# A change to a kernel

A Trainium2 kernel in raw Bass for eight cores. Each change is traced through the code before it is run; then its result is given, and at the end why.

## The inputs

From the reference program:

~~~python
kernel_name = 'mk_sandwich_d2_jaxref_1024_98ed29'
~~~

The reference program's inputs, by name, type and shape, before any split over the cores:

~~~text
L0_attn_x: float32 [16, 2048, 1024]
L0_attn_wq: float32 [1024, 256]
L0_attn_bq: float32 [256]
L0_attn_wqc: float32 [256, 896]
L0_attn_bqc: float32 [896]
L0_attn_wqr: float32 [1024, 128]
L0_attn_bqr: float32 [128]
L0_attn_wkv: float32 [1024, 256]
L0_attn_bkv: float32 [256]
L0_attn_wkr: float32 [1024, 128]
L0_attn_bkr: float32 [128]
L0_attn_wkc: float32 [256, 896]
L0_attn_bkc: float32 [896]
L0_attn_wv: float32 [256, 1024]
L0_attn_bv: float32 [1024]
L0_attn_wo: float32 [1024, 1024]
L0_attn_bo: float32 [1024]
L0_ffn_W_fc: float32 [4096, 1024]
L0_ffn_ln_w: float32 [4096]
L0_ffn_ln_b: float32 [4096]
L0_ffn_W_proj: float32 [1024, 4096]
L1_attn_w_qkv: float32 [1024, 3072]
L1_attn_w_out: float32 [1024, 1024]
L1_attn_b_out: float32 [1024]
L1_attn_mask_logits: float32 [33]
L1_ffn_q_node_w: float32 [15, 1024]
L1_ffn_q_node_b: float32 [15]
L1_ffn_q_w1: float32 [16, 1024, 64]
L1_ffn_q_b1: float32 [16, 64]
L1_ffn_q_w2: float32 [16, 64, 1024]
L1_ffn_q_b2: float32 [16, 1024]
L1_ffn_k_node_w: float32 [15, 1024]
L1_ffn_k_node_b: float32 [15]
L1_ffn_k_w1: float32 [16, 1024, 64]
L1_ffn_k_b1: float32 [16, 64]
L1_ffn_k_w2: float32 [16, 64, 1024]
L1_ffn_k_b2: float32 [16, 1024]
L1_ffn_v_node_w: float32 [15, 1024]
L1_ffn_v_node_b: float32 [15]
L1_ffn_v_w1: float32 [16, 1024, 64]
L1_ffn_v_b1: float32 [16, 64]
L1_ffn_v_w2: float32 [16, 64, 1024]
L1_ffn_v_b2: float32 [16, 1024]
~~~

## The kernel

This version passes the check below. Parts that the changes do not touch are left out, as marked.

~~~python
import math
import numpy as np
from contextlib import ExitStack
import concourse.bass as bass
import concourse.mybir as mybir
from concourse.bass_utils import run_bass_kernel_spmd
F32 = mybir.dt.float32
BF16 = mybir.dt.bfloat16
AF = mybir.ActivationFunctionType
ALU = mybir.AluOpType
AX = mybir.AxisListType
P = 128
S = 2048
D = 1024
NT = 16
NQB = 4
NSEQ = 2
# ... lines 18 to 22 left out
MXC = 112
XT_KB, K_KB, V_KB, Q_KB, WO_KB = 0, 32, 64, 97, 129
STG_KB, PT_KB, QZ_KB, POST_KB = 145, 153, 159, 179
TRI_KB, E16_KB, ONEROW_KB, MX_KB = 191, 191.25, 191.53125, 191.78125
EC_KB, SUM_KB, REC_KB, ROW_KB, G_KB, NW_KB = 192, 194, 196, 197, 199, 203
ONES_KB = 205.5
ARENA_KB = 206
class Queue:
# ... lines 31 to 36 left out
    def put(self, fn, after=(), signal=True, landing=None):
# ... lines 38 to 42 left out
        for name, tok in most.items():
# ... lines 44 to 56 left out
    def run(self, e):
        for fn, waits, inc in self.items:
            last = None
            if waits and self.attach and fn is not None:
# ... lines 61 to 85 left out
        self.idx = idx
        self.free = []
        self.ready = 0.0
class Side:
    def __init__(self):
        self.gens = []
    def add(self, gen):
        self.gens.append(gen)
    def step(self, n=1):
        for _ in range(n):
            for _ in range(len(self.gens)):
# ... lines 97 to 102 left out
                if waits is not True:
                    break
class Ctx:
    def __init__(self, nc, stack):
# ... lines 107 to 112 left out
        self.gp = Queue(sem("gp"), True)
        self.sp = Queue(sem("sp"), True)
        self.nland = 0
        self.arena = stack.enter_context(
            nc.sbuf_tensor("arena", [P, int(ARENA_KB * 512)], BF16))
# ... lines 118 to 121 left out
        self.bank = [Bank(i) for i in range(8)]
        self.side = Side()
# ... lines 124 to 130 left out
    def bf(self, kb, n, p0=0, p1=P):
        o = int(round(kb * 512))
        return self.arena[p0:p1, o:o + n]
    def f32(self, kb, n, p0=0, p1=P):
        o = int(round(kb * 512))
        return self.arena[p0:p1, o:o + 2 * n].bitcast(F32)
# ... lines 137 to 145 left out
    def ps(self, b, n=1):
        return self.pall[:, b * 512:(b + n) * 512]
    def psbf(self, b):
        return self.pall[:, b * 512:(b + 1) * 512].bitcast(BF16)
    def mm(self, out, lhsT, rhs, start, stop, after=(), signal=False):
        return self.pe.put(lambda e: e.matmul(out, lhsT, rhs, start=start, stop=stop),
                           after, signal)
    def tr(self, out, in_, ident, after=(), signal=False):
# ... lines 154 to 157 left out
    def activ(self, out, in_, func, bias=0.0, scale=1.0, after=()):
        return self.act.put(
            lambda e: e.activation(out, in_, func, bias=bias, scale=scale), after)
    def tt(self, q, out, a, b, op, after=()):
        return q.put(lambda e: e.tensor_tensor(out, a, b, op), after)
    def ts(self, q, out, a, s1, s2, op0, op1=None, after=(), accum=None):
        if op1 is None:
            return q.put(lambda e: e.tensor_scalar(out, a, s1, None, op0,
                                                   accum_out=accum), after)
        return q.put(lambda e: e.tensor_scalar(out, a, s1, s2, op0, op1,
                                               accum_out=accum), after)
    def stt(self, q, out, a, s, b, op0, op1, after=()):
        return q.put(lambda e: e.scalar_tensor_tensor(out, a, s, b, op0, op1), after)
    def copy(self, q, out, in_, after=()):
        return q.put(lambda e: e.tensor_copy(out, in_), after)
    def red(self, out, in_, op, after=(), absval=None):
        return self.dve.put(
            lambda e: e.tensor_reduce(out, in_, AX.X, op, apply_absolute_value=absval),
            after)
    def memset(self, q, ap, v, after=()):
        return q.put(lambda e: e.memset(ap, v), after)
    def dmat(self, out, in_, landing, after=()):
        return self.sp.put(lambda e: e.dma_start_transpose(out, in_), after,
                           landing=landing)
    def dma(self, out, in_, landing, after=(), q=None):
        return (q or self.sp).put(lambda e: e.dma_start(out=out, in_=in_), after,
                                  landing=landing)
    def tick(self, dt, ns=1, nb=0):
# ... lines 186 to 204 left out
    def take(self, n=1, first=False):
        while True:
            ready = [b for b in self.xpool if b.ready <= self.now]
            if len(ready) >= n and (first or not self.want):
                break
            self.want = self.want or first
            yield True
        if first:
            self.want = False
        ready.sort(key=lambda b: b.idx)
        got = ready[:n]
        for b in got:
            self.xpool.remove(b)
        return got
    def give(self, banks, tok, lag):
        for b in banks:
            b.free = [tok]
            b.ready = self.now + lag
            self.xpool.append(b)
def v3(ap, a, b):
    return ap.rearrange("p (a b) -> p a b", a=a)
def dims(ap, shape):
    return bass.AP(ap.tensor, ap.offset, [list(ap.ap[0])] + shape)
def host_prep(inp):
# ... lines 229 to 259 left out
    nb = np.zeros((80, 1), np.float32)
    for i, t in enumerate(("q", "k", "v")):
        nw[:, 32 * i:32 * i + 15] = np.asarray(inp[f"L1_ffn_{t}_node_w"]).T
        nb[32 * i:32 * i + 15, 0] = np.asarray(inp[f"L1_ffn_{t}_node_b"])
        nb[32 * i + 15, 0] = 1.0
# ... lines 265 to 268 left out
        b2 = np.zeros((MXC, 1024), np.float32)
# ... lines 270 to 272 left out
    d["l1f_nb"] = nb
    return d
def host_consts():
# ... lines 276 to 284 left out
    sn = np.sin(emb).T.copy()
# ... lines 286 to 306 left out
    mx = np.zeros((16, 16), np.float32)
    for leaf in range(16):
        mx[15, leaf] = -4.0
        cur = 0
        for lev in range(4):
            bit = (leaf >> (3 - lev)) & 1
            if bit:
                mx[cur, leaf] += 1.0
            else:
                mx[cur, leaf] -= 1.0
                mx[15, leaf] += 1.0
            cur = 2 * cur + 1 + bit
    mh = np.zeros((3, 80, 1024), np.float32)
    mxx = np.zeros((80, MXC), np.float32)
    mxx[15, 48:] = -4.0
    for i in range(3):
        mh[i, 32 * i:32 * i + 16] = np.repeat(mx, 64, axis=1) * BIG
        mxx[32 * i:32 * i + 16, 16 * i:16 * i + 16] = mx
    c["c_mh"] = mh
    c["c_mx"] = mxx
    return c
INPUTS = {
    "x_in": (NSEQ, S, D), "c_ident": (P, P), "c_cos": (P, S), "c_sin": (P, S),
    "c_tri": (P, P), "c_e16": (P, 142), "c_ec": (P, 1024), "c_dftc": (33, 128),
    "c_dfts": (33, 128), "c_dftk": (33, 1), "c_mh": (3, 80, 1024), "c_mx": (80, MXC),
# ... lines 332 to 340 left out
for _t in "qkv":
    INPUTS[f"l1f_{_t}_w1"] = (1024, 1024)
    INPUTS[f"l1f_{_t}_w2"] = (1024, 1024)
    INPUTS[f"l1f_{_t}_b1"] = (P, 8)
    INPUTS[f"l1f_{_t}_b2"] = (MXC, 1024)
CAST = ["l1f_v_w1", "l1f_v_w2", "l1f_k_w1", "l1f_k_w2",
        "l1f_q_w1", "l1f_q_w2"]
def declare(nc, k):
    d = {}
    for n, shape in INPUTS.items():
        d[n] = nc.dram_tensor(n, list(shape), F32, kind="ExternalInput").ap()
    inner = lambda n, shape, dt: nc.dram_tensor(n, shape, dt, kind="Internal").ap()
    d["z"] = inner("z_scr", [NSEQ, S, D], F32)
    d["wfc"] = inner("wfc_scr", [8, P, 8 * 512], BF16)
# ... lines 355 to 360 stand in the diff
    k.d = d
def emit_consts(k):
    d = k.d
    k.tri = k.bf(TRI_KB, 128)
    k.e16 = k.bf(E16_KB, 142)
    k.onerow = k.bf(ONEROW_KB, 128)
    k.mx = k.bf(MX_KB, MXC, 0, 80)
    k.ec = k.bf(EC_KB, 1024)
    k.rec = k.bf(REC_KB, 512)
    k.brow = k.bf(ROW_KB, 1024)
    k.ones = k.f32(ONES_KB, 128)
    k.onesb = dims(k.bf(ONES_KB, 256)[:, 1:2], [[2, 128]])
    k.i16 = k.col(16)
    k.epsneg = k.col(1)
    k.half = k.col(1)
    z = k.memset(k.gp, k.onerow, 0.0)
    t = [k.memset(k.gp, k.ones, 1.0), k.memset(k.gp, k.epsneg, -0.5),
         k.memset(k.gp, k.half, 0.5), k.memset(k.gp, k.rec, 0.0),
         k.memset(k.gp, k.brow, 0.0),
         k.memset(k.gp, k.onerow[0:1, :], 1.0, [z])]
    k.t_ones = t[-1]
    k.bias = {}
    for n in ("l0_bq", "l0_bkv", "l0_bqc", "l0_bkc", "l0_bqr", "l0_bkr",
              "l1f_q_b1", "l1f_k_b1", "l1f_v_b1", "l0f_lnw"):
        k.bias[n] = k.col(INPUTS[n][1])
    k.nb = k.col(1)[0:80, :]
    k.cnegs = [[k.col(1) for _ in range(NT)] for _ in range(NSEQ)]
    k.scr = [dict(st=k.col(12), ag=k.col(2), ve=k.col(1), rs=k.col(1)) for _ in range(NSCR)]
    k.nscr = 0
    k.xr = [k.f32(POST_KB + 4 * i, 1024) for i in range(2)]
    k.xrl = [k.landing() for _ in range(2)]
    k.xst = [k.landing() for _ in range(2)]
    k.xrfree = [[], []]
    k.xnb = [k.bf(POST_KB + 8 + 2 * i, 1024) for i in range(2)]
# ... lines 395 to 398 left out
    k.XT = v3(k.bf(XT_KB, 8 * S), 8, S)
    k.K = v3(k.bf(K_KB, 8 * S), 8, S)
    k.Q = v3(k.bf(Q_KB, 8 * S), 8, S)
    k.V = k.bf(V_KB, 16 * 1040)
    k.WO = v3(k.bf(WO_KB, 8 * 1024), 8, 1024)
# ... lines 404 to 406 left out
    k.zone = {}
    k.want = False
def emit_late_consts(k):
    d = k.d
    k.t_const = [k.dma(ap, d[n], k.landing()) for n, ap in k.bias.items()]
    k.t_const.append(k.dma(k.nb, d["l1f_nb"], k.landing()))
    k.t_i16 = k.dma(k.i16[0:16, :], d["c_ident"][0:16, 0:16], k.landing())
    k.t_ec = k.dma(k.ec, d["c_ec"], k.landing(), q=k.gp)
    k.t_tri = [k.dma(k.tri, d["c_tri"], k.landing(), q=k.gp),
               k.dma(k.e16, d["c_e16"], k.landing(), q=k.gp)]
    k.t_mx = k.dma(k.mx, d["c_mx"], k.landing(), q=k.gp)
def land(k, name):
    if name not in k.l:
        k.l[name] = k.landing()
    return k.l[name]
def tile_rows(t):
    return slice(t * P, (t + 1) * P)
def load_resid(k, src, t, after):
# ... lines 425 to 429 left out
    tok = k.dma(k.xr[i], src[tile_rows(t), :], k.xrl[i], [after, k.xrfree[i]])
    return i, tok
def emit_stats(k, halves, after, scale=None):
# ... lines 433 to 437 left out
    if scale is None:
        e_ = k.ts(k.dve, s["ve"], s["ag"][:, 1:2], EPS, None, ALU.add, after=c)
    else:
        f = k.ts(k.dve, s["ve"], s["ag"][:, 1:2], scale, scale, ALU.mult, ALU.mult,
                 after=c)
        e_ = k.ts(k.dve, s["ve"], s["ve"], EPS, None, ALU.add, after=f)
    r = k.tt(k.gp, s["rs"], s["ve"], k.epsneg, ALU.pow, after=[e_, k.t_ones])
    return s, c, r
def emit_norm_tile(k, src, src_tok, t, xt_free, xout, lo=None):
    s, c, r = emit_stats(k, (src[:, 0:512], src[:, 512:1024]), src_tok)
# ... lines 448 to 451 left out
    a = k.ts(k.dve, xnb, src, s["ag"][:, 0:1], s["rs"], ALU.subtract, ALU.mult,
             after=[c, r, k.xnbfree[j]])
    done = [a]
    if lo is not None:
        done.append(lo["emit"](src, s, xnb, a))
    yield
    w = k.dmat(k.XT[:, :, tile_rows(t)], xnb, k.xnbl[j], [a, xt_free])
    k.xnbfree[j] = [w]
    if lo is not None:
        lo["tr"](t)
    xout[t] = w
    return done
def emit_post(k, ps, ps_tok, banks_give, t, xi, x_tok, seq, xt_free, xout, lo=None):
# ... lines 465 to 468 left out
    a = k.stt(k.dve, z, ps, s["rs"], z, ALU.mult, ALU.add, after=[r, x_tok])
    banks_give(a)
    m = k.stt(k.dve, cn, s["ag"][:, 0:1], s["rs"], cn, ALU.mult, ALU.add, after=[c, r])
    st = k.dma(k.d["z"][seq][tile_rows(t), :], z, k.xst[xi], [a])
# ... lines 473 to 475 left out
    k.xrfree[xi] = [st] + done
# ... lines 477 to 480 left out
def emit_attention(k, tag, causal, bias_of, bias_tok, q_tok, k_tok, v_tok, finish, rate):
    pt = [v3(k.bf(PT_KB + 2 * i, 1024), 2, 512) for i in range(3)]
# ... lines 483 to 486 left out
    for qb in range(NQB):
# ... lines 488 to 502 left out
    def emit_s(i):
        qb, c, kt, off, last = steps[i]
# ... lines 505 to 514 left out
        src = v3(k.ps(s[0].idx, 2), 2, 512)[:, :, off:512]
        dst = pt[j][:, :, off:512]
# ... lines 517 to 525 left out
    def emit_pv(i):
        qb, c, kt, off, last = steps[i]
# ... lines 528 to 541 left out
        w1 = k.copy(k.dve, stg[par][:, 512:1024], k.ps(k.ob[1].idx), [tok, stg_free[par]])
# ... lines 543 to 567 left out
        n, qb, toks, evac = state["late"]
# ... lines 569 to 595 left out
def emit_finish_qb(k, qb, r, evac, w_tok, load_src, load_after, seq, xt_free, xout,
                   lo=None, after_tiles=None):
# ... lines 598 to 602 left out
        tok = k.mm(k.ps(b.idx), k.ec[:, c * 128:(c + 1) * 128], k.rec, True, True,
                   [r, b.free, k.t_ec, k.t_ones], True)
# ... lines 605 to 616 left out
        ps = k.ps(banks[0].idx, 2)
        ts_ = tile_rows(t)
        n = 0
        for half in range(2):
# ... lines 621 to 647 left out
        dict(wq=165, wkv=169, wqr=145, wkr=149, cos=153, sin=157, wqc=161, wv=175)]
def a_state(k, wstart):
    k.astate = {"w": {}, "xin": [None] * NT, "wstart": wstart}
def emit_a_weights(k, seq):
    d = k.d
    st = k.astate
    def wload(name, kb, kc, n, after=()):
        v = v3(k.bf(kb, kc * n), kc, n)
        tok = k.dma(v, d[name].rearrange("(c p) m -> p c m", p=P), land(k, name),
                    [st["wstart"], after], q=k.gp)
# ... lines 658 to 676 left out
def emit_a_start(k, seq, start):
    d = k.d
    st = k.astate
# ... lines 680 to 698 left out
    def tile(t):
        i = t % 4
        src = xs[i]
# ... lines 702 to 721 left out
def emit_block_a(k, seq, xout):
    d = k.d
    zone = k.zone
    if seq == 0:
# ... lines 726 to 729 left out
        first = emit_a_weights(k, 0)
# ... lines 731 to 741 left out
    ct, st = st_["cos"], st_["sin"]
# ... lines 743 to 757 left out
    for nq in range(NQB):
        while any(xin[t] is None for t in range(4 * nq, 4 * nq + 4)):
            k.idle()
        cs = slice(nq * 512, (nq + 1) * 512)
        xts = [xin[t] for t in range(4 * nq, 4 * nq + 4)]
        for name, bname, dst in (("l0_wqr", "l0_bqr", k.Q), ("l0_wkr", "l0_bkr", k.K)):
# ... lines 764 to 770 left out
            t1 = k.f32(V_KB + 4 * i, 512)
# ... lines 772 to 784 left out
        for name, bname, dst in (("l0_wq", "l0_bq", cq), ("l0_wkv", "l0_bkv", ckv)):
            wv_, wt = w[name]
            for oc in range(2):
                b, tok = group(lambda kc: wv_[:, kc, oc * 128:(oc + 1) * 128],
                               lambda kc: k.XT[:, kc, cs], 8, [xts, wt])
                a = k.activ(dst[:, oc, cs], k.ps(b.idx), AF.Gelu,
                            bias=k.bias[bname][:, oc:oc + 1],
# ... lines 792 to 809 left out
    def v_tile():
        t = len(vtoks)
        s = (k.bank[6], k.bank[7])
        ps = k.ps(6, 2)
        for half in range(2):
# ... lines 815 to 819 left out
        src = ps.rearrange("p (c h d) -> p c h d", c=8, h=2)
# ... lines 821 to 832 left out
    def norm_mms(c, dst, tok, first, last):
        i = state["nsq"] % 2
        state["nsq"] += 1
        sq = k.tt(k.dve, sqb[i], dst[:, c, :], dst[:, c, :], ALU.mult, [tok, sqfree[i]])
        def later():
            for nq in range(4):
                t_ = k.mm(k.ps(nq), k.e16[:, 14 - 2 * c:142 - 2 * c],
# ... lines 840 to 845 left out
    for idx, (wname, bname, src, dst, rb) in enumerate((
# ... lines 847 to 850 left out
        later = [norm_mms(7, dst, [tq[(rb, nq)] for nq in range(4)], True, False)]
        for c in range(7):
            for nq in range(NQB):
                cs = slice(nq * 512, (nq + 1) * 512)
                b, tok = group(lambda kc: wv_[:, kc, c * 128:(c + 1) * 128],
                               lambda kc: src[:, kc, cs], 2, [tq[(sb, nq)], wt])
                a = k.activ(dst[:, c, cs], k.ps(b.idx), AF.Gelu,
                            bias=k.bias[bname][:, c:c + 1],
# ... lines 859 to 867 left out
        t_ = later.pop(0)()
# ... lines 869 to 871 left out
    k2 = k.named("a_k2m", 1)[0:16, :]
# ... lines 873 to 878 left out
    tok = k.mm(k.ps(0)[:, 0:64], k.ones[0:16, :], pr16, True, True,
               [m3, k.t_ones, k.bank[0].free], True)
    nb32 = k.named("a_nb", 32)
    m4 = k.red(nb32, k.ps(0)[:, 0:64].rearrange("p (a b) -> p a b", b=2), ALU.max, [tok])
    k.bank[0].free = [m4]
    m5 = k.tt(k.gp, nb32, nb32, dims(k.half[:, 0:1], [[0, 32]]), ALU.pow, [m4])
    while len(vtoks) < NT:
        tok = v_tile()
# ... lines 887 to 898 left out
        k.xrfree[i] = list(sqfree)
# ... lines 900 to 924 left out
    tok = k.dma(k.f32(QZ_KB + 4 * j, 1024), quant_tile(k, m, i), land(k, f"q{j}"), fr[j])
    return j, tok
def emit_quant_sum(k, m):
    acc = k.named(f"qacc{m}", 32)
    jobs = [quant_load(k, m, 0), quant_load(k, m, 1)]
    yield from k.pause(3.0)
    for i in range(32):
        j, tok = jobs.pop(0)
# ... lines 933 to 938 left out
def emit_quant_thr(k, m):
    acc = k.named(f"qacc{m}", 32)
# ... lines 941 to 943 left out
    tok = k.mm(k.ps(b.idx)[:, 0:1], k.ones, acc[:, 0:1], True, True, [r, b.free, k.t_ones],
               True)
# ... lines 946 to 960 left out
def emit_quant_tiles(k):
    d = k.d
    zone = k.zone
    t1 = [k.bf(kb, 512) for kb in (QZ_KB + 12, QZ_KB + 13, NW_KB, NW_KB + 1)]
# ... lines 965 to 1016 left out
    for m in range(2):
        thr, tt_ = zone[f"thr{m}"]
        jobs = [quant_load(k, m, 0), quant_load(k, m, 1)]
        yield from k.pause(3.0)
        for i in range(32):
# ... lines 1022 to 1026 left out
            W = k.f32(QZ_KB + 4 * j, 1024)
# ... lines 1028 to 1057 left out
def emit_prep_wqf(k):
    d = k.d
    zone = k.zone
# ... lines 1061 to 1082 left out
    tok = k.mm(k.ps(bk.idx)[:, 0:64], tab[0:33, 3, :], tab[0:33, 1, 0:64], False, True,
               (), True)
# ... lines 1085 to 1100 left out
    for c in range(8):
        W = Ws[c % 2]
        ev = []
        for hh in range(2):
            (bk,) = yield from k.take()
            for q in range(4):
                dc_ = hh * 4 + q
                t_ = k.mm(k.ps(bk.idx)[:, q * 128:(q + 1) * 128],
# ... lines 1109 to 1133 left out
def emit_block_b(k, seq, xin, xout):
    d = k.d
    zone = k.zone
# ... lines 1137 to 1141 left out
    SQ = [k.bf(NW_KB + i, 512) for i in range(2)]
# ... lines 1143 to 1154 left out
    sq_free = [zone.get("qz_done", []), zone.get("qz_done", [])]
# ... lines 1156 to 1160 left out
    slots = [(k.bank[4], k.bank[5]), (k.bank[6], k.bank[7])]
    proj_last = []
    w2_toks = []
    def w2_load(i, after):
        w2_toks.append(k.dma(W2[:, 8 * i:8 * i + 8, :], d["w2"][:, 8 * i:8 * i + 8, :],
                             land(k, f"w2_{i}"), [after, zone["w2_st"]]))
    for i in range(2):
        w2_load(i, zone["vfree"])
    kfree = [k.last_qk]
    xt_last_mm = None
    for g in range(4):
        cs = slice(g * 512, (g + 1) * 512)
        while any(xin[t] is None for t in range(4 * g, 4 * g + 4)):
            k.idle()
        xts = [xin[t] for t in range(4 * g, 4 * g + 4)]
        for hc in range(32):
            n = g * 8 + hc // 4
            i = n % 2
            b = hb[hc % 3]
            for dc in range(8):
                tok = k.mm(k.ps(b.idx), WF[i][:, dc, (hc % 4) * 128:(hc % 4 + 1) * 128],
                           k.XT[:, dc, cs], dc == 0, dc == 7,
                           [xts, wf[i], b.free] if dc == 0 else (), dc == 7)
            if hc % 4 == 3:
# ... lines 1185 to 1187 left out
            a = k.activ(HG[:, hc, :], k.ps(b.idx), AF.Gelu,
                        after=[tok, proj_last, kfree])
            b.free = [a]
            j = hc % 2
            q = k.activ(SQ[j], HG[:, hc, :], AF.Square, after=[a, sq_free[j]])
            if hc == 0:
                s1 = k.copy(k.gp, S1, HG[:, hc, :], [a, hfree])
                s2 = k.copy(k.dve, S2, SQ[j], [q, hfree])
            else:
                s1 = k.tt(k.gp, S1, S1, HG[:, hc, :], ALU.add, [a, s1])
                s2 = k.tt(k.dve, S2, S2, SQ[j], ALU.add, [q, s2])
            sq_free[j] = [s2]
            k.tick(1.75, 3, 1)
            if hc == 31:
                k.drain()
            if len(w2_toks) == 2 and not k.side.gens:
                for i in range(2, 4):
                    w2_load(i, [zone["vfree"], zone["o"], zone["wo"]])
        xt_free = [tok]
        if g == 3:
            zone["t_wk"] = k.dma(v3(k.bf(QZ_KB, 8192), 8, 1024),
                                 d["l1_wk"].rearrange("(c p) m -> p c m", p=P),
                                 land(k, "c_wk"), xt_free, q=k.gp)
        if g == 0:
            lo = k.f32(147, 1024)
            bc = []
            for nm, ap, row in (("u", ubc, 0), ("v", vbc, 1), ("l", lo, 2)):
                for h in range(2):
                    src = d["uv"][32 * h + row:32 * h + row + 1, :]
                    src = bass.AP(src.tensor, src.offset, [[0, P], [1, 512]])
                    bc.append(k.dma(ap[:, h * 512:(h + 1) * 512], src,
                                    land(k, f"bc{nm}{h}"),
                                    [zone["uv_st"], zone["wo"], zone["stg"],
                                     zone["pt"]]))
            vt = k.tt(k.dve, vbc, vbc, lo, ALU.add, bc)
            ty_free = [[vt], [vt]]
        bk = k.bank[3]
# ... lines 1225 to 1227 left out
        for si, Sx in enumerate((S1, S2)):
            for t in range(4):
                tok = k.mm(k.ps(3)[:, si * 4 + t:si * 4 + t + 1],
                           Sx[:, t * 128:(t + 1) * 128], k.ones[:, 0:1], True, True,
                           [s1, s2, bk.free, k.t_ones] if si + t == 0 else (), si + t == 4)
        hfree = [tok]
        m = k.ts(k.dve, mu4, k.ps(3)[:, 0:4], -1.0 / 4096.0, None, ALU.mult, after=[tok])
        v_ = k.ts(k.dve, v4, k.ps(3)[:, 4:8], 1.0 / 4096.0, EPS, ALU.mult, ALU.add)
        q_ = k.tt(k.dve, r4, mu4, mu4, ALU.mult, [m])
        v_ = k.tt(k.dve, v4, v4, r4, ALU.subtract, [v_, q_])
        r_ = k.tt(k.gp, r4, v4, dims(k.epsneg, [[0, 4]]), ALU.pow, [v_])
        bk.free = [m, v_]
        k.xpool = [bk]
        if seq == 0 and g == 0:
            k.bg.add(emit_prep_wqf(k))
        for tl in range(4):
# ... lines 1244 to 1247 left out
            for hc in range(32):
                for half in range(2):
                    hs = slice(half * 512, (half + 1) * 512)
                    tok = k.mm(ps[:, hs], HG[:, hc, tl * 128:(tl + 1) * 128],
                               W2[:, hc, hs], hc == 0, hc == 31,
                               ([a, s[half].free] if hc == 0 else []) +
                               [w2_toks[hc // 8]], hc == 31 and half == 1)
                if hc % 4 == 3:
# ... lines 1256 to 1258 left out
            y1 = k.stt(k.dve, ty, ubc, mu4[:, tl:tl + 1], ps, ALU.mult, ALU.add,
                       [tok, m, bc, ty_free[t % 2]])
            s[0].free = [y1]
            s[1].free = [y1]
            y2 = k.stt(k.dve, ty, ty, r4[:, tl:tl + 1], vbc, ALU.mult, ALU.add, [y1, r_, vt])
            def post(t=t, ty=ty, y2=y2, xi=xi, x_tok=x_tok, xt_free=xt_free):
                def give(a_):
                    ty_free[t % 2] = [a_]
                yield from emit_post(k, ty, y2, give, t, xi, x_tok, seq, xt_free,
                                     xout)
            k.side.add(post())
    while k.bg.gens:
        k.tick(0.3, 0, 1)
# ... lines 1272 to 1281 stand in the diff
    pend = []
    WK = v3(k.bf(QZ_KB, 8192), 8, 1024)
    def wide(name):
        return d[name].rearrange("(c p) m -> p c m", p=P)
    t_wk = zone["t_wk"]
    WV = k.WO
    busy = [zone["b_hg"], zone["b_dve"]]
    t_bo = k.dma(k.brow[0:1, :], d["l1_bo"], k.l["brow"], busy, q=k.gp)
    nwf = v3(k.f32(Q_KB, 640), 8, 80)
    t_nw = k.dma(nwf, d["l1f_nw"].rearrange("(c p) m -> p c m", p=P), land(k, "nwf"), busy)
    nwh = v3(k.bf(NW_KB, 640), 8, 80)
    nwl = v3(k.bf(NW_KB + 1.25, 640), 8, 80)
    n1 = k.copy(k.dve, nwh, nwf, [t_nw, zone.get("c_nwfree", [])])
    n2 = k.tt(k.dve, nwl, nwf, nwh, ALU.subtract, [n1])
    ring = [k.bank[i] for i in (4, 5, 6, 7)]
# ... lines 1297 to 1299 left out
    nsq = 0
    later = []
    k2 = k.named("c_k2", 4)[0:16, :]
    reds = []
    for nq in range(NQB):
        cs = slice(nq * 512, (nq + 1) * 512)
        while any(xin[t] is None for t in range(4 * nq, 4 * nq + 4)):
            k.idle()
        xts = [xin[t] for t in range(4 * nq, 4 * nq + 4)]
        if nq == 1:
            t_wv = k.dma(WV, wide("l1_wv"), land(k, "c_wv"), busy, q=k.gp)
        nb = k.bank[nq % 3]
        for c in range(8):
            b = ring[nring % 4]
            nring += 1
            for dc in range(8):
                tok = k.mm(k.ps(b.idx), WK[:, dc, c * 128:(c + 1) * 128], k.XT[:, dc, cs],
                           dc == 0, dc == 7, [xts, t_wk, b.free] if dc == 0 else (),
                           dc == 7)
            a = k.activ(k.K[:, c, cs], k.ps(b.idx), AF.Identity, after=[tok, zone["b_hg"]])
            b.free = [a]
            i = nsq % 4
            nsq += 1
            sq = k.tt(k.gp if nsq % 2 else k.dve, sqb[i], k.K[:, c, cs], k.K[:, c, cs],
                      ALU.mult, [a, sqfree[i], busy])
            def nm(c=c, i=i, sq=sq, nb=nb, nq=nq):
                t_ = k.mm(k.ps(nb.idx), k.e16[:, 14 - 2 * c:142 - 2 * c], sqb[i],
                          c == 0, c == 7, [sq, k.t_tri, nb.free if c == 0 else []],
                          True)
                sqfree[i] = [t_]
                if c == 7:
                    r = k.red(k2[:, nq:nq + 1], k.ps(nb.idx)[0:16, :], ALU.max, [t_])
                    nb.free = [r]
                    reds.append(r)
            later.append(nm)
            if len(later) > 2:
                later.pop(0)()
# ... lines 1337 to 1340 left out
    wqs = [v3(k.bf(QZ_KB + 2 + 2 * i, 1024), 8, 128) for i in range(2)]
    wql = [land(k, "wq0"), land(k, "wq1")]
    wqfree = [[], []]
    q2 = [k.named(f"c_q2{i}", 1)[0:16, :] for i in range(2)]
    nbias = [k.named("a_nb", 32)[:, 8 * i:8 * i + 8] for i in range(2)]
    pr = [k.named("a_pr", 64)[:, 16 * i:16 * i + 16] for i in range(2)]
    qtok = {}
    btok = {}
    k2m = k.named("c_k2m", 1)[0:16, :]
    sq2 = [k.bf(QZ_KB + i, 512) for i in range(2)]
# ... lines 1351 to 1353 left out
    def emit_q(qb):
        cs = slice(qb * 512, (qb + 1) * 512)
        xts = [xin[t] for t in range(4 * qb, 4 * qb + 4)]
# ... lines 1357 to 1361 left out
        jobs = [wq_load(0), wq_load(1)]
        (nb,) = yield from k.take()
        nbfree = list(nb.free)
        lat = []
        toks = []
        for c in range(8):
            i, wt = jobs.pop(0)
            (b,) = yield from k.take()
            for dc in range(8):
                tok = k.mm(k.ps(b.idx), wqs[i][:, dc, :], k.XT[:, dc, cs], dc == 0,
                           dc == 7, [xts, wt, b.free] if dc == 0 else (), dc == 7)
                if dc in (1, 3, 5):
                    yield
            wqfree[i] = [tok]
            if c + 2 < 8:
                jobs.append(wq_load(c + 2))
            yield
            a = k.copy(k.dve, k.Q[:, c, cs], k.ps(b.idx), [tok, busy])
            k.give([b], a, 1.4)
            toks.append(a)
            sq = k.tt(k.gp, sq2[c % 2], k.Q[:, c, cs], k.Q[:, c, cs], ALU.mult,
                      [a, sq2free[c % 2], wk_done])
            def nm(c=c, sq=sq):
                t_ = k.mm(k.ps(nb.idx), k.e16[:, 14 - 2 * c:142 - 2 * c],
                          sq2[c % 2], c == 0, c == 7, [sq, nbfree if c == 0 else []], True)
                sq2free[c % 2] = [t_]
                return t_
            lat.append(nm)
            if len(lat) > 1:
                lat.pop(0)()
        xt_free[qb] = [tok]
        yield from k.pause(2.2)
        t_ = lat.pop(0)()
        zone["q_done"] = [t_]
        yield
        i = qb % 2
        r = k.red(q2[i], k.ps(nb.idx)[0:16, :], ALU.max, [t_])
        k.give([nb], r, 1.2)
        r = k.tt(k.dve, q2[i], q2[i], k2m, ALU.mult, [r, k2done])
        r = k.ts(k.dve, pr[i][0:16, :], k.i16[0:16, :], q2[i], None, ALU.mult, after=[r])
        yield from k.pause(1.5)
        (b,) = yield from k.take()
        t_ = k.mm(k.ps(b.idx)[:, 0:16], k.ones[0:16, :], pr[i][0:16, :], True, True,
                  [r, b.free], True)
        yield
        r = k.red(nbias[i], k.ps(b.idx)[:, 0:16].rearrange("p (a b) -> p a b", b=2),
                  ALU.max, [t_])
        k.give([b], r, 0.8)
        r = k.tt(k.gp, nbias[i], nbias[i], dims(k.half[:, 0:1], [[0, 8]]), ALU.pow, [r])
        yield from k.pause(1.5)
        btok[qb] = k.ts(k.dve, nbias[i], nbias[i], -0.125, None, ALU.mult, after=[r])
        qtok[qb] = toks
    while later:
        later.pop(0)()
    k2done = k.red(k2m, k2, ALU.max, reds)
    k.xpool = [k.bank[0], k.bank[1]]
    q0 = emit_q(0)
    vo = emit_vones(k, [busy])
    slots = [(k.bank[4], k.bank[5]), (k.bank[6], k.bank[7]), (k.bank[2], k.bank[3])]
    vts = []
    k.side.add(q0)
    for t in range(NT):
        s = slots[t % 3]
        ps = k.ps(s[0].idx, 2)
        for half in range(2):
            hs = slice(half * 512, (half + 1) * 512)
            for dc in range(8):
                tok = k.mm(ps[:, hs], k.XT[:, dc, tile_rows(t)], WV[:, dc, hs], dc == 0,
                           dc == 7, [t_wv, xin[t], s[half].free] if dc == 0 else (),
                           dc == 7)
            k.tick(2.1, 1 if t < 2 else 3)
        out = dims(k.V[:, t * 1040:t * 1040 + 1], [[130, 8], [66, 2], [1, 64]])
        a = k.activ(out, ps.rearrange("p (c h d) -> p c h d", c=8, h=2), AF.Identity,
# ... lines 1435 to 1439 left out
    t_wo = k.dma(k.WO, wide("l1_wo"), land(k, "c_wo"), wv_done, q=k.gp)
    if seq == 0:
        k.bg.add(emit_casts(k))
    k.xpool = [k.bank[6], k.bank[7]]
    k.bank[6].free = list(k.bank[6].free)
    xn32 = k.f32(QZ_KB + 6, 1024)
    lob = k.bf(QZ_KB + 10, 1024)
    XLT = v3(k.bf(QZ_KB + 12, 4096), 8, 512)
    G = k.bf(G_KB, S, 0, 80)
    fr = {"xn32": [wk_done], "lob": [wk_done], "xlt": [wk_done]}
    lot = {}
    def lo_emit(src, s, xnb, a):
        f = k.ts(k.dve, xn32, src, s["ag"][:, 0:1], s["rs"], ALU.subtract, ALU.mult,
                 after=[fr["xn32"]])
        g = k.tt(k.dve, lob, xn32, xnb, ALU.subtract, [f, a, fr["lob"]])
# ... lines 1455 to 1457 left out
    def lo_tr(t):
        w = k.dmat(XLT[:, :, (t % 4) * 128:(t % 4 + 1) * 128], lob, land(k, "lot"),
# ... lines 1460 to 1462 left out
    def route(qb):
        cs = slice(qb * 512, (qb + 1) * 512)
        (b,) = yield from k.take()
        ps = k.ps(b.idx)[0:80, :]
# ... lines 1467 to 1469 left out
        for wgt, src in ((nwh, None), (nwl, None), (nwh, XLT)):
            for dc in range(8):
                rhs = k.XT[:, dc, cs] if src is None else XLT[:, dc, :]
                tok = k.mm(ps, wgt[:, dc, :], rhs, n == 0, n == 23,
                           [need, n1, n2, b.free] if n == 0 else (), n == 23)
                n += 1
                if n % 2 == 0:
                    yield
        fr["xlt"] = [tok]
        zone["c_nwfree"] = [tok]
        yield
        g = k.ts(k.dve, G[:, cs], ps, k.nb, 0.0, ALU.add, ALU.is_ge, after=[tok])
        k.give([b], g, 1.2)
        zone["g_tok"][qb] = g
# ... lines 1484 to 1489 stand in the diff
                              route)
    k.zone["pt"] = [[n1, n2] for _ in range(3)]
    k.zone["stg"] = [[n1, n2], [n1, n2]]
    def qtokens(qb):
        while qb not in qtok:
            k.idle()
        return qtok[qb]
    def btokens(qb):
        while qb not in btok:
            k.idle()
        return btok[qb]
    k.side.add(emit_q(1))
    def q_then_finish(qb, r, evac):
# ... lines 1503 to 1510 stand in the diff
    emit_attention(k, "c", False,
                   lambda qb, c: nbias[qb % 2][:, c:c + 1], btokens, qtokens, k_tok, [a],
                   q_then_finish, lambda qb, i: (2 if qb and i % 4 == 0 else 1, 1))
    while k.bg.gens:
        k.tick(0.3, 0, 1)
def emit_block_d(k, seq, xin):
    d = k.d
    zone = k.zone
    W = {}
    def wload(f, i, a1, after):
        t1 = k.dma(a1, d[f"h_l1f_{f}_w{i}"], land(k, f"d_{f}{i}"),
                   [k.cast[f"l1f_{f}_w{i}"], after])
        W[(f, i)] = (a1, t1)
# ... lines 1524 to 1531 stand in the diff
        b2[f] = (ap, k.dma(ap, d[f"l1f_{f}_b2"], land(k, f"b2{f}"), after, q=k.gp))
# ... lines 1533 to 1541 stand in the diff
    lo = min(b.idx for b in k.ob)
    hring = [k.bank[0], k.bank[1]]
    oring = [k.bank[2], k.bank[3]] + k.ob
    gt = zone["g_tok"]
    k2 = k.named("d_k2", 4)
# ... lines 1547 to 1566 stand in the diff
        H = HM[i]
        cs = slice(g * 512, (g + 1) * 512)
        while gt[g] is None or any(xin[t] is None for t in range(4 * g, 4 * g + 4)):
            k.idle()
        xts = [xin[t] for t in range(4 * g, 4 * g + 4)]
# ... lines 1572 to 1615 stand in the diff
            st["no"] += 1
            ps = k.ps(b.idx)
            ws = slice(ds * 128, (ds + 1) * 128)
            k.mm(ps, ap[:, ws], SEL[g], True, False, [tb, toks, t2, b.free])
            for hc in range(8):
                tok = k.mm(ps, w2[:, hc, ws], H[:, hc, :], False, hc == 7, (), hc == 7)
            st["alt"] += 1
            if st["alt"] % 2:
                a = k.activ(dst[:, ds, cs], ps, AF.Identity, after=[tok, after])
            else:
                a = k.copy(k.dve, dst[:, ds, cs], ps, [tok, after])
            b.free = [a]
            res.append(a)
            j = st["nsq"] % 2
# ... lines 1630 to 1649 stand in the diff
        w2, t2 = W[("v", 2)]
        ap, tb = b2["v"]
        slots = [(k.bank[2], k.bank[3]), (k.bank[lo], k.bank[lo + 1])]
        for tl in range(4):
            t = 4 * g + tl
            s = slots[t % 2]
            ps = k.ps(s[0].idx, 2)
            tsl = slice(tl * 128, (tl + 1) * 128)
            for half in range(2):
                hs = slice(half * 512, (half + 1) * 512)
                k.mm(ps[:, hs], SEL[g][:, tsl], ap[:, hs], True, False,
                     [tb, toks, t2, s[half].free])
                for hc in range(8):
                    tok = k.mm(ps[:, hs], H[:, hc, tsl], w2[:, hc, hs], False, hc == 7, (),
                               hc == 7)
            if t % 2:
                a = k.activ(V[:, t, :], ps, AF.Identity, after=[tok, late])
            else:
                a = k.copy(k.dve, V[:, t, :], ps, [tok, late])
            k.tick(3.9, 6)
            rest_of_weights()
            s[0].free = [a]
            s[1].free = [a]
            outtok["v"].append(a)
        hm_free[i] = [tok]
        return tok
    jobs = [(f, g) for f in ("v", "k", "q") for g in range(4)]
# ... lines 1677 to 1706 stand in the diff
    psfree = [[qtok], [qtok]]
    sring = [k.bank[0], k.bank[1], k.bank[2], k.bank[3]]
    slots = [(k.bank[4], k.bank[5]), (k.bank[6], k.bank[7])]
    k.xpool = []
    ptok = {}
    sstate = {"n": 0}
    rec = [k.named("b_mu", 4), k.named("b_r", 4)]
    def scores(qb):
        i = qb % 2
        cs = slice(qb * 512, (qb + 1) * 512)
        acc = None
        toks = []
        for kt in range(16):
            b = sring[sstate["n"] % 4]
            sstate["n"] += 1
            for dc in range(8):
                tok = k.mm(k.ps(b.idx), k.K[:, dc, kt * 128:(kt + 1) * 128],
                           k.XT[:, dc, cs], dc == 0, dc == 7,
                           [outtok["k"], outtok["q"], b.free] if dc == 0 else (), dc == 7)
            e = k.activ(Pm[i][:, kt, :], k.ps(b.idx), AF.Exp, bias=nb4[:, qb:qb + 1],
                        scale=1.0 / 32.0, after=[tok, btok[qb], pfree[i]])
            b.free = [e]
            toks.append(e)
            if kt == 0:
                acc = k.copy(k.dve, PS[i], Pm[i][:, kt, :], [e, psfree[i]])
# ... lines 1732 to 1737 stand in the diff
        i = qb % 2
        toks, acc = ptok[qb]
        b = sring[sstate["n"] % 4]
        sstate["n"] += 1
        for tl in range(4):
            tok = k.mm(k.ps(b.idx)[:, tl:tl + 1], PS[i][:, tl * 128:(tl + 1) * 128],
                       k.ones[:, 0:1], True, True, [acc, b.free], tl == 3)
        psfree[i] = [tok]
        r = k.dve.put(lambda e: e.reciprocal(rec[i], k.ps(b.idx)[:, 0:4]),
                      [tok])
        b.free = [r]
        for tl in range(4):
            t = 4 * qb + tl
            s = slots[t % 2]
            ps = k.ps(s[0].idx, 2)
            xi, x_tok = k.main(load_resid(k, d["z"][seq], t, [k.zt[t]]))
            for kt in range(16):
                for half in range(2):
                    hs = slice(half * 512, (half + 1) * 512)
                    tok = k.mm(ps[:, hs], Pm[i][:, kt, tl * 128:(tl + 1) * 128],
                               V[:, kt, hs], kt == 0, kt == 15,
                               [toks, outtok["v"], s[half].free] if kt == 0 else (),
                               kt == 15 and half == 1)
                if kt % 4 == 3:
                    k.tick(2.1, 2)
            def post(t=t, ps=ps, s=s, tok=tok, xi=xi, x_tok=x_tok, rc=rec[i][:, tl:tl + 1],
# ... lines 1764 to 1769 left out
                a1 = k.tt(k.dve, sc["rs"], sc["rs"], rc, ALU.mult, [rr])
                a2 = k.stt(k.dve, z, ps, sc["rs"], z, ALU.mult, ALU.add, [a1, x_tok])
                s[0].free = [a2]
                s[1].free = [a2]
                a3 = k.stt(k.dve, sc["ve"], sc["ag"][:, 0:1], sc["rs"], cn, ALU.mult,
                           ALU.add, [a1, c])
                a4 = k.ts(k.dve, z, z, sc["ve"], None, ALU.subtract, after=[a2, a3])
                o = k.dma(d["y_out"][seq][tile_rows(t), :], z, k.xst[xi], [a4])
                k.xrfree[xi] = [o]
                k.xrbusy[xi] = False
                k.outs.append(o)
                zone["d_last"] = a4
                yield
            g = post()
            next(g)
            k.side.add(g)
# ... lines 1786 to 1792 stand in the diff
    scores(1)
    values(0)
    scores(2)
    values(1)
    send = scores(3)
    if seq + 1 < NSEQ:
        k.side.add(emit_a_start(k, seq + 1, [send]))
    values(2)
    end = values(3)
    while any(k.xrbusy):
        k.idle()
    zone["end"] = [end, zone["d_last"]]
def emit_all(k):
    emit_consts(k)
    for seq in range(NSEQ):
# ... lines 1808 to 1812 left out
    for q in (k.sp, k.gp):
        q.put(None, k.outs)
def build_program():
    nc = bass.Bass("TRN2", target_bir_lowering=False)
    with ExitStack() as stack:
# ... lines 1818 to 1821 left out
        block.gpsimd(lambda e: k.gp.run(e))
# ... lines 1823 to 1827 left out
def kernel(**inputs):
# ... lines 1829 to 1833 left out
    for c in range(NCORE):
        m = dict(prep)
        m["x_in"] = np.ascontiguousarray(x[2 * c:2 * c + 2])
        in_maps.append(m)
    res = run_bass_kernel_spmd(nc, in_maps, core_ids=list(range(NCORE)))
    return np.concatenate([r["y_out"] for r in res.results], axis=0).reshape(16, S, D)
~~~

## The check

Each version is built for the chip and then run in the instruction-level simulator with its race detector on. The run must end, and the outputs must be finite and agree with the reference within bounds. A version can fail by a data race, a semaphore race, a deadlock, NaN or inf, wrong values, a read of memory that it has not written, or a refusal by the build. The simulator fills memory that was never written with NaN and refuses most reads of bytes that still belong to an earlier tile. The race detector takes semaphore waits and drains, with what follows from them, as order. Queue order serves between TensorE's matmuls and transposes, except in the row-tile case below; on another engine it does not order a compute instruction's write after an earlier compute instruction's read, whatever the distance. It also counts as data races, when nothing orders them, two engines on one PSUM bank and 32-partition quadrant, reads included; two matmuls from different row tiles of one tiling mode into one bank and quadrant; and two Pool instructions in which different Q7 cores both read or both write the same 16 partitions, the cores being counted from each operand's start partition. A wait on an engine's compute instruction covers its earlier compute instructions. Most reads of SBUF or PSUM bytes last written under another tensor's name are refused, padding included.

## Change 1, to the kernel above

~~~diff
--- before.py
+++ after.py
@@ -355,6 +355,7 @@
     d["w2"] = inner("w2_scr", [P, 32, 1024], BF16)
     d["uv"] = inner("uv_scr", [64, 512], F32)
     d["wqf"] = inner("wqf_scr", [8, P, 1024], BF16)
+    d["sel"] = inner("sel_scr", [NSEQ, 4, 48, 512], BF16)
     for n in CAST:
         d["h_" + n] = inner("h_" + n, [P, 8, 1024], BF16)
     d["y_out"] = nc.dram_tensor("y_out", [NSEQ, S, D], F32, kind="ExternalOutput").ap()
@@ -1272,10 +1273,10 @@
     zone["b_xt_free"] = xt_free
     zone["b_hg"] = proj_last
     zone["b_dve"] = [y2, zone["wqf_done"]]
-MH_KB = dict(v=QZ_KB + 2, k=QZ_KB + 12, q=QZ_KB + 14)
-def load_mask(k, f, after):
-    return k.dma(k.bf(MH_KB[f], 1024, 0, 80), k.d["c_mh"]["qkv".index(f)],
-                 land(k, f"mh{f}"), after, q=k.gp)
+MH_KB = QZ_KB + 2
+SEL_KB = (QZ_KB + 4, QZ_KB + 5, 96, QZ_KB + 6)
+def load_mask(k, after):
+    return k.dma(k.bf(MH_KB, 1024, 0, 80), k.d["c_mh"][2], land(k, "mhv"), after, q=k.gp)
 def emit_block_c(k, seq, xin, xout):
     d = k.d
     zone = k.zone
@@ -1484,6 +1485,7 @@
         zone["xlt_done"] = tok
     lo = {"emit": lo_emit, "tr": lo_tr}
     zone["g_tok"] = [None] * NQB
+    zone["sel"] = [None] * NQB
     def finish(qb, r, evac):
         return emit_finish_qb(k, qb, r, evac, [t_wo, t_bo], d["z"][seq],
                               lambda t: k.zt[t], seq, [xt_free[qb], wv_done], xout, lo,
@@ -1503,8 +1505,18 @@
         if qb + 2 < NQB:
             yield from emit_q(qb + 2)
         if qb + 2 == 3:
-            zone["mhv"] = load_mask(k, "v", [zone["q_done"]])
+            zone["mhv"] = load_mask(k, [zone["q_done"]])
         yield from finish(qb, r, evac)
+        if qb == 2:
+            for g in range(2):
+                (b,) = yield from k.take()
+                tok = k.mm(k.ps(b.idx)[0:MXC, :], k.mx, G[:, g * 512:(g + 1) * 512], True,
+                           True, [k.t_mx, zone["g_tok"][g], b.free], True)
+                yield
+                zone["sel"][g] = k.ts(k.dve, k.bf(SEL_KB[g], 512, 0, MXC),
+                                      k.ps(b.idx)[0:MXC, :], -0.5, None, ALU.is_ge,
+                                      after=[tok, zone["q_done"]])
+                k.give([b], zone["sel"][g], 1.4)
         if qb == 1:
             zone["vw1"] = k.dma(k.Q[:, :, 0:1024], d["h_l1f_v_w1"], land(k, "d_v1"),
                                 [zone["o"], k.cast["l1f_v_w1"]])
@@ -1524,8 +1536,8 @@
     W[("v", 1)] = (k.Q[:, :, 0:1024], zone["vw1"])
     late = [zone["vfree"], zone["stg"], zone["pt"], zone["sum"], zone["q_done"]]
     wload("v", 2, v3(k.bf(48, 8192), 8, 1024), [k.last_qk])
-    mh = {f: k.bf(MH_KB[f], 1024, 0, 80) for f in "qkv"}
-    t_mh = {"v": zone["mhv"]}
+    mh = k.bf(MH_KB, 1024, 0, 80)
+    t_mh = zone["mhv"]
     b2 = {}
     def b2load(f, kb, after):
         ap = k.bf(kb, 1024, 0, MXC)
@@ -1533,9 +1545,18 @@
     b2load("v", SUM_KB, late)
     G = k.bf(G_KB, S, 0, 80)
     HM = [v3(k.bf(STG_KB + 8 * i, 4096), 8, 512) for i in range(2)]
-    hm_free = [[late], [late]]
-    SEL = [k.bf(kb, 512, 0, MXC) for kb in (QZ_KB + 4, QZ_KB + 5, 96, QZ_KB + 6)]
-    sel = [None] * 4
+    hm_free = [[late], [zone["vfree"], zone["pt"], zone["q_done"]]]
+    SEL = [k.bf(kb, 512, 0, MXC) for kb in SEL_KB]
+    sel = zone["sel"]
+    sel_st = [None] * 4
+    MS = [v3(k.bf(kb, 4096), 8, 512) for kb in (QZ_KB + 12, POST_KB)]
+    ms_tok = [None] * 2
+    ms_free = [[], []]
+    ACC = k.f32(QZ_KB + 7, 512)
+    ACCB = k.bf(POST_KB + 9, 512)
+    acc_free = []
+    accb_free = []
+    norms = []
     V = v3(k.bf(V_KB, 16 * 1024), 16, 1024)
     SQ = [k.bf(POST_KB + 8 + 2 * i, 512) for i in range(2)]
     sq_free = [[], []]
@@ -1547,20 +1568,28 @@
     q2 = k.named("d_q2", 4)
     kmx = k.named("d_kmx", 1)
     nb4 = k.named("d_nb", 4)
-    st = {"nh": 0, "no": 0, "ns": 0, "nsq": 0, "alt": 0}
+    st = {"nh": 0, "no": 0, "ns": 1, "nsq": 0, "alt": 0}
     outtok = {"q": [], "k": [], "v": []}
     btok = {}
     def rest_of_weights(force=False):
-        if "k" in t_mh or (k.side.gens and not force):
+        if ("k", 1) in W or (k.side.gens and not force):
             return
         k.drain()
         att = [late, zone["o"], zone["wo"], zone["rec"], zone["xlt_done"]]
         wload("k", 1, k.Q[:, :, 1024:2048], att)
         wload("k", 2, k.WO, att)
-        for f in "kq":
-            t_mh[f] = load_mask(k, f, att)
-        b2load("k", QZ_KB + 18, att)
         b2load("q", ROW_KB, att)
+    def mask_load(n):
+        f, g = jobs[n]
+        i = n % 2
+        src = d["sel"][seq][g]
+        ms_tok[i] = []
+        for h in range(2):
+            row = src[16 * "qkv".index(f) + h:16 * "qkv".index(f) + h + 1, :]
+            ms_tok[i].append(k.dma(
+                MS[i][64 * h:64 * h + 64],
+                bass.AP(row.tensor, row.offset, [[0, 64], [1024, 8], [1, 512]]),
+                land(k, f"ms{i}{h}"), [ms_free[i], sel_st[g]]))
     def hidden(f, g):
         i = st["ns"] % 2
         st["ns"] += 1
@@ -1572,44 +1601,54 @@
         w1, t1 = W[(f, 1)]
         b1 = k.bias[f"l1f_{f}_b1"]
         if f == "v":
-            b = hring[st["nh"] % 2]
-            st["nh"] += 1
-            tok = k.mm(k.ps(b.idx)[0:MXC, :], k.mx, G[:, cs], True, True,
-                       [k.t_mx, gt[g], b.free], True)
-            sel[g] = k.ts(k.dve, SEL[g], k.ps(b.idx)[0:MXC, :], -0.5, None, ALU.is_ge,
-                          after=[tok, late, zone["xlt_done"]])
-            b.free = [sel[g]]
+            if sel[g] is None:
+                b = hring[st["nh"] % 2]
+                st["nh"] += 1
+                tok = k.mm(k.ps(b.idx)[0:MXC, :], k.mx, G[:, cs], True, True,
+                           [k.t_mx, gt[g], b.free], True)
+                sel[g] = k.ts(k.dve, SEL[g], k.ps(b.idx)[0:MXC, :], -0.5, None, ALU.is_ge,
+                              after=[tok, late, zone["xlt_done"]])
+                b.free = [sel[g]]
+            sel_st[g] = k.dma(d["sel"][seq][g], SEL[g][0:48, :], land(k, f"sel{g}"), sel[g])
         toks = [sel[g]]
+        j = jobs.index((f, g)) % 2
         for hc in range(8):
             b = hring[st["nh"] % 2]
             st["nh"] += 1
             ps = k.ps(b.idx)
-            k.mm(ps, mh[f][:, hc * 128:(hc + 1) * 128], G[:, cs], True, False,
-                 [t_mh[f], gt[g], b.free])
+            if f == "v":
+                k.mm(ps, mh[:, hc * 128:(hc + 1) * 128], G[:, cs], True, False,
+                     [t_mh, gt[g], b.free])
             for dc in range(8):
-                tok = k.mm(ps, w1[:, dc, hc * 128:(hc + 1) * 128], k.XT[:, dc, cs], False,
-                           dc == 7, [t1, xts] if dc == 0 else (), dc == 7)
+                tok = k.mm(ps, w1[:, dc, hc * 128:(hc + 1) * 128], k.XT[:, dc, cs],
+                           f != "v" and dc == 0, dc == 7,
+                           [t1, xts, b.free] if dc == 0 else (), dc == 7)
             st["alt"] += 1
-            if st["alt"] % 2:
-                a = k.activ(H[:, hc, :], ps, AF.Relu, bias=b1[:, hc:hc + 1],
+            if f != "v":
+                r = k.activ(H[:, hc, :], ps, AF.Relu, bias=b1[:, hc:hc + 1],
+                            after=[tok, hm_free[i]])
+                a = k.tt(k.dve, H[:, hc, :], H[:, hc, :], MS[j][:, hc, :], ALU.mult,
+                         [r, ms_tok[j]])
+                ms_free[j] = [a]
+            elif st["alt"] % 2:
+                a = r = k.activ(H[:, hc, :], ps, AF.Relu, bias=b1[:, hc:hc + 1],
                             after=[tok, hm_free[i]])
             else:
-                a = k.ts(k.dve, H[:, hc, :], ps, b1[:, hc:hc + 1], 0.0, ALU.add, ALU.max,
-                         after=[tok, hm_free[i]])
-            b.free = [a]
+                a = r = k.ts(k.dve, H[:, hc, :], ps, b1[:, hc:hc + 1], 0.0, ALU.add,
+                             ALU.max, after=[tok, hm_free[i]])
+            b.free = [r]
             toks.append(a)
             k.tick(2.0, 3)
+            if hc == 2 and norms:
+                norms.pop(0)()
             rest_of_weights()
         return i, toks, tok
-    def out_fm(f, g, hd, dst, after, mx_dst):
+    def out_fm(f, g, hd, dst, after, mx_dst, then):
         i, toks, _ = hd
         H = HM[i]
         cs = slice(g * 512, (g + 1) * 512)
         w2, t2 = W[(f, 2)]
         ap, tb = b2[f]
-        nb = k.bank[11 - lo]
-        later = []
-        first = list(nb.free)
         res = []
         for ds in range(8):
             b = oring[st["no"] % 4]
@@ -1630,20 +1669,27 @@
             st["nsq"] += 1
             sq = k.tt(k.gp, SQ[j], dst[:, ds, cs], dst[:, ds, cs], ALU.mult,
                       [a, sq_free[j]])
-            def nm(ds=ds, j=j, sq=sq):
-                t_ = k.mm(k.ps(nb.idx), k.onesb, SQ[j], ds == 0, ds == 7,
-                          [sq, first, k.t_ones], True)
-                sq_free[j] = [t_]
-                return t_
-            later.append(nm)
-            if len(later) > 1:
-                later.pop(0)()
+            if ds == 0:
+                acc = k.copy(k.dve, ACC, SQ[j], [sq, acc_free])
+            else:
+                acc = k.tt(k.dve, ACC if ds < 7 else ACCB, ACC, SQ[j], ALU.add,
+                           [sq, acc] + (accb_free if ds == 7 else []))
+            sq_free[j] = [acc]
+            if ds == 2 and norms:
+                norms.pop(0)()
         hm_free[i] = [tok]
-        t_ = later.pop(0)()
-        r = k.red(mx_dst, k.ps(nb.idx), ALU.max, [t_])
-        nb.free = [r]
+        acc_free[:] = [acc]
+        def norm(acc=acc):
+            nb = k.bank[11 - lo]
+            t_ = k.mm(k.ps(nb.idx), k.onesb, ACCB, True, True, [acc, nb.free, k.t_ones],
+                      True)
+            accb_free[:] = [t_]
+            r = k.red(mx_dst, k.ps(nb.idx), ALU.max, [t_])
+            nb.free = [r]
+            then(r)
+        norms.append(norm)
         outtok[f] += res
-        return r, tok
+        return tok
     def out_v(g, hd):
         i, toks, _ = hd
         H = HM[i]
@@ -1677,30 +1723,41 @@
     hd = hidden(*jobs[0])
     vlast = None
     kr = []
+    def k_norm(r):
+        kr.append(r)
+        if len(kr) == 4:
+            st["kdone"] = k.red(kmx, k2, ALU.max, kr)
+    def q_norm(r, g):
+        r = k.tt(k.dve, q2[:, g:g + 1], q2[:, g:g + 1], kmx, ALU.mult, [r, st["kdone"]])
+        r = k.tt(k.gp, q2[:, g:g + 1], q2[:, g:g + 1], k.half, ALU.pow, [r])
+        btok[g] = k.ts(k.dve, nb4[:, g:g + 1], q2[:, g:g + 1], -1.0 / 32.0, None,
+                       ALU.mult, after=[r])
     for n in range(12):
         f, g = jobs[n]
         if n == 2:
+            vlast = out_v(g, hd)
             rest_of_weights(True)
+        if n >= 3 and n + 1 < 12:
+            if n == 3:
+                ms_free = [[zone["xlt_done"], hd[2]], [k.xrfree[0], k.xrfree[1]]]
+            mask_load(n + 1)
         nxt = hidden(*jobs[n + 1]) if n + 1 < 12 else None
+        if n == 2:
+            b2load("k", MH_KB, [nxt[2]])
         if n == 3:
             wload("q", 1, k.Q[:, :, 0:1024], [hd[2]])
         if n == 6:
             wload("q", 2, k.Q[:, :, 1024:2048], [nxt[2]])
-        if f == "v":
+        if f == "v" and n != 2:
             vlast = out_v(g, hd)
         elif f == "k":
-            r, ktok = out_fm("k", g, hd, k.K, [vlast], k2[:, g:g + 1])
-            kr.append(r)
-            if g == 3:
-                kdone = k.red(kmx, k2, ALU.max, kr)
-        else:
-            r, qtok = out_fm("q", g, hd, k.XT, [hd[2]], q2[:, g:g + 1])
-            r = k.tt(k.dve, q2[:, g:g + 1], q2[:, g:g + 1], kmx, ALU.mult, [r, kdone])
-            r = k.tt(k.gp, q2[:, g:g + 1], q2[:, g:g + 1], k.half, ALU.pow, [r])
-            btok[g] = k.ts(k.dve, nb4[:, g:g + 1], q2[:, g:g + 1], -1.0 / 32.0, None,
-                           ALU.mult, after=[r])
-        hlast = hd[2]
+            ktok = out_fm("k", g, hd, k.K, [vlast], k2[:, g:g + 1], k_norm)
+        elif f == "q":
+            qtok = out_fm("q", g, hd, k.XT, [hd[2]], q2[:, g:g + 1],
+                          lambda r, g=g: q_norm(r, g))
         hd = nxt
+    for i in range(2):
+        k.xrfree[i] = list(k.xrfree[i]) + [ms_free]
     Pm = [v3(k.bf(113 + 16 * i, 8192), 16, 512) for i in range(2)]
     pfree = [[qtok], [qtok]]
     PS = [k.f32(QZ_KB + 16 + 2 * i, 512) for i in range(2)]
@@ -1732,6 +1789,8 @@
             else:
                 acc = k.tt(k.dve, PS[i], PS[i], Pm[i][:, kt, :], ALU.add, [e, acc])
             k.tick(2.1, 1)
+            if norms:
+                norms.pop(0)()
         ptok[qb] = (toks, acc)
         return tok
     def values(qb):
@@ -1786,7 +1845,7 @@
         pfree[i] = [tok]
         return tok
     if seq + 1 < NSEQ:
-        a_state(k, [qtok])
+        a_state(k, [qtok, acc_free])
         for _ in emit_a_weights(k, seq + 1):
             pass
     scores(0)
~~~

### Trace

1. Hunks in order.
- `declare`: a new DRAM scratch `sel` [2,4,48,512] BF16.
- Masks: one `MH_KB` = 161. `SEL_KB` = 163, 164, 96, 165.
- Block C: `zone["sel"]`. After `finish` at `qb == 2`, selectors 0 and 1 are computed on an xpool bank.
- Block D setup: `hm_free[1]` is narrowed and `ns` starts at 1. `MS` sits at 171..179 and 179..187 KB, `ACC` at 166..168, `ACCB` at 188..189.
- `rest_of_weights` drops the k/q masks and b2 k. `mask_load` is new.
- `hidden` stores the selector, masks k/q by a DVE multiply and pops `norms`.
- `out_fm` replaces eight norm matmuls with a DVE accumulation and one deferred matmul.
- Job loop: `out_v(2)` comes before the forced drain, b2 k is loaded at `MH_KB`, `xrfree` is extended.
- `scores` pops `norms`; `a_state` gains `acc_free`.

2. Early selectors. Do 163..165 KB still hold something live? `wqs[1]` is at QZ+4 = 163..165, read by the projection matmuls of `emit_q(3)`. The write has `after=[tok, zone["q_done"]]`, and `q_done` is the last norm matmul of the latest `emit_q`, later on PE than every projection matmul. `emit_q(3)` runs in the qb 1 generator, and attention at qb 3 cannot start before `qtok[3]`, set after `q_done`. `xn32` starts at 165, so selectors 0 and 1 miss it. `G` columns 0..1023 are covered by `g_tok[0]` and `g_tok[1]`.

3. Can block D compute selector 0 while the generator also writes it? `if sel[g] is None` would do so if the qb 2 generator were unfinished when D starts. It has the whole of attention qb 3: 8 x 16 = 128 steps at 1 or 2 side steps each, about 160. In qb 1 and 2 such a span carries an `emit_q` as well as a finish; here only the finish and two short matmuls. `Side.step`, `tick` and most of `emit_finish_qb` are left out, so the exact count cannot be formed. The printed rates point to completion, and this stays a residual risk.

4. Selectors 2 and 3. `SEL[2]` at 96..97 overlaps the tail of C's V (64 + 32.5 KB) and waits on `late`, which holds `vfree`. `SEL[3]` at 165 lies on `xn32`; it is emitted in `hidden` for job 3, after `rest_of_weights(True)` drained, so `xlt_done` is route 3's token. That token follows the low-part transpose, which follows the DVE read of `xn32`.

5. HM. `ns` = 1 gives job 0 HM[1] (153..161), job 1 HM[0], job 2 HM[1], job 3 HM[0]. HM[1] covers PT (153..159) and `sq2` (159..161); its free list has `pt` and `q_done`. HM[0] covers STG and keeps `late`. With `out_v(2)` moved ahead, job 3 takes HM[0], freed by `out_v(1)`. The move holds.

6. Mask contents. The old mask used `np.repeat(mx, 64)`: unit hc*128+p belongs to leaf 2hc + (p >= 64). The new source row starts at 16i+h with steps `[1024, 8]`, two rows of 512 each, giving row 16i+h+2hc. For k, h = 1, hc = 7 this is row 31; the highest row read is below 48. `mxx` puts tree i's leaves at columns 16i..16i+15, so order agrees. The selector is 0 or 1, and relu times it equals the former large negative bias before relu. Both sides of each DMA are BF16, so no cast is asked of the SP queue; the DMA page of the Trainium skill ties casts to GpSimd, and allows a source to repeat elements.

7. Mask load ordering. n = 3 loads job 4 into MS[0], n = 4 job 5 into MS[1], n = 10 job 11 into MS[1]; `j = jobs.index((f, g)) % 2` matches. MS[0] lies on XLT: `ms_free[0]` = `xlt_done` and job 3's last matmul. MS[1] lies on `xr[0]` and `xr[1]`: it waits both `xrfree`, final after the drain. Later loads wait `ms_free[i]`, the DVE multiply of job n-2, which itself waited `ms_tok`, so a landing is never raised again before its wait. The DRAM read waits `sel_st[g]`, set in the v jobs; each sequence has its own slice. The landing allocator is left out; the net growth is six names.

8. Masked hidden. ACT writes H after `[tok, hm_free[i]]`; DVE multiplies in place after `[r, ms_tok[j]]`; `toks` receives `a`, while the bank is released by `r`, its only reader. For k/q the accumulation group starts by `f != "v" and dc == 0`, with `b.free` in that instruction's waits. For v the mask matmul still starts the group.

9. b2 k at 161..163. The `mh` reads end with job 3; the load waits `nxt[2]`, job 3's last matmul. `out_fm("k")` first reads it at n = 4 through `tb`.

10. ACC chain. Does `ACC` at 166..168 overwrite `xn32` unordered, its first `acc_free` being empty? The copy waits `sq`, then `a`, then the out matmul, whose weights `("k", 2)` waited `xlt_done`. Ordered. `ACCB` lies in `xnb[0]`; its readers are the transposes (matmuls waited `xin`) and the low-part subtraction, behind route. Each `tt` waits `acc`, and `sq_free[j] = [acc]` orders Pool's rewrite of SQ. At ds 7 `accb_free` must be fresh: k0's norm is popped in `hidden(6)`, before k1's ds 7; q2's is popped at ds 2 of q3, before q3's ds 7.

11. Do all norms arrive in time? k3 is popped in `hidden(9)`, setting `kdone`; q0 in `hidden(10)`, q1 in `hidden(11)`, q2 in out q3, q3 at kt 0 of `scores(0)`. `btok[0]` exists before `scores(0)`, `btok[3]` before `scores(3)`. Bank 11-lo is outside `hring`, `oring` and `sring`; the matmul waits `nb.free`, and `values` later waits the bank's `free`. Bits rounded in `ACCB` only move a softmax shift.

12. Reuse afterwards. PS at 175..179 waits `qtok`, which follows all multiplies reading MS[0]. `xrfree` gains `ms_free` before `values` loads residuals. Next-sequence weights at 165 wait `acc_free`; those on SEL and MS wait `qtok`, reached through `ms_tok` and `sel_st`. The next input's transposes wait `send`, a PE token later than the q3 norm, so `ACCB` is read out by then.

13. Deadlock. Every new wait names a token emitted earlier, so in-order queues give no cycle.

14. No fault was found. The riskiest new access is MS[1] over the residual buffers, closed by `[k.xrfree[0], k.xrfree[1]]` after the drain and by the extension of `k.xrfree`. The remaining doubt is the double write of selectors 0 and 1 in step 3. The version is expected to pass.

Verdict before the run: it passes the check (chance of passing: 79 in 100).

### Result

The version passed the check. It also gave the right result on a Trainium2 chip.

## Why change 1 passed

A near version failed with a data race:

~~~text
RaceCondition: Single-core race (core 0)
WRITE(arena) without proper synchronization with prior op READ(arena) which is PE instruction #9292, but this WRITE is only synchronized with PE instructions through #9283.
Prior Instruction I-15869 :  PE Matmult out=[dt.float32@pall_set+2560:[[4096, 128], [1, 512]]] in=[dt.bfloat16@arena_set+96256:[[105472, 128], [1, 512]], dt.bfloat16@arena_set+105217:[[105472, 128], [2, 128]]] start_tensor_calc=True stop_tensor_calc=True tile_size=(128, 128) tile_position=(0, 0)  update:S[pe]++1
[cut]
~~~

From that version to this one:

~~~diff
--- before.py
+++ after.py
@@ -1676,4 +1676,6 @@
                            [sq, acc] + (accb_free if ds == 7 else []))
             sq_free[j] = [acc]
+            if ds == 2 and norms:
+                norms.pop(0)()
         hm_free[i] = [tok]
         acc_free[:] = [acc]
~~~

The easiest place to break is the single `ACCB` buffer. Each `out_fm` overwrites it at `ds == 7`, and its only reader is the deferred norm matmul. Most norms are popped inside a later `hidden`: k0's in `hidden(6)` and q1's in `hidden(11)`. The q2 norm is appended at n = 10, after `hidden(11)` has been emitted, and n = 11 has no further `hidden`.

The two lines `if ds == 2 and norms:` and `norms.pop(0)()` in `out_fm` emit q2's matmul within q3. `accb_free[:] = [t_]` is then fresh when q3's `ds == 7` evaluates `accb_free`, so the DVE write waits for that read.

Without these lines q2's norm is first popped in `scores(0)`. The message fits. The read at element 96256 is 188 KB, which is `ACCB`; 105217 with step 2 is `k.onesb`; the output at 2560 is bank 5. PE #9283 is likely q3's last output matmul, followed by eight score matmuls and the norm at #9292. The cut message does not name the writer; it is likely q3's `ds == 7` addition, ordered after #9283 through `sq` but not after #9292. The deciding rule comes from the check and the message: a write needs a wait that covers an earlier read on another engine.

The trace in hindsight. Step 10 decided it: "q2's is popped at ds 2 of q3, before q3's ds 7" is exactly what the near version lacked. Step 7 has one false count: "the DVE multiply of job n-2". With n the loop index, as that step uses it, `mask_load(n + 1)` reuses the slot of job n-1, whose multiply sets `ms_free[i]`; the order it claims still holds. The other recounted numbers hold, among them the net six landing names, row 31 and the pop schedule of step 11. Step 3 rested on the left-out `Side.step` and `tick`; the pass shows no harm from the double selector write in the run, without showing the step count.

To carry over. When a read is deferred through a list that a later loop pops, run the last two trips by hand and check that each deferred read is emitted before the next overwrite of its single buffer takes its free token.
